# A change to a kernel

A Trainium2 kernel in raw Bass. Each change is traced through the code before it is run; then its result is given, and at the end why.

## The inputs

From the reference program:

~~~python
kernel_name = 'mk_decoder_postln_d1_seqx_r4_9ede7a'
~~~

The reference program's inputs, by name, type and shape:

~~~text
x: float32 [4, 512, 512]
fside_BxS2xS2_0: float32 [4, 512, 512]
ctx_1024: float32 [4, 512, 256]
L0_attn_Wq: float32 [512, 512]
L0_attn_bq: float32 [512]
L0_attn_Wk: float32 [512, 512]
L0_attn_bk: float32 [512]
L0_attn_Wv: float32 [512, 512]
L0_attn_bv: float32 [512]
L0_attn_Wg: float32 [512, 512]
L0_attn_bg: float32 [512]
L0_attn_Wo: float32 [512, 512]
L0_attn_bo: float32 [512]
L0_ffn_gate_w: float32 [8, 512]
L0_ffn_w1: float32 [1408, 512]
L0_ffn_w3: float32 [1408, 512]
L0_ffn_w2: float32 [512, 1408]
L0_ffn_a1: float32 [8, 16, 512]
L0_ffn_b1: float32 [8, 1408, 16]
L0_ffn_a3: float32 [8, 16, 512]
L0_ffn_b3: float32 [8, 1408, 16]
L0_ffn_a2: float32 [8, 16, 1408]
L0_ffn_b2: float32 [8, 512, 16]
~~~

## The kernel

This version passes the check below. Parts that the changes do not touch are left out, as marked.

~~~python
from contextlib import ExitStack
import concourse.bass as bass
from concourse import mybir
F32 = mybir.dt.float32
F32R = mybir.dt.float32r
BF16 = mybir.dt.bfloat16
ALU = mybir.AluOpType
ACT = mybir.ActivationFunctionType
AX = mybir.AxisListType
P = 128
B = 4
T = 512
D = 512
# ... lines 14 to 17 left out
KT = D // P
# ... lines 19 to 22 left out
LN_EPS = 1e-5
DEN_EPS = 1e-6
Q_EPS = 1e-6
# ... lines 26 to 31 stand in the diff
R = 16
LORA_SCALE = 2.0
NU = 2 * P + E
UP = 2 * D + 2 * P
DOWN = P + D
FAR = -3.0e38
N_TILES = B * FT
RING = 4
# ... lines 40 to 46 stand in the diff
    if b == 0 and (f, late) in ((5, 1), (6, 0)):
        return f - 5
    step = 2 * (f - (5 if b == 1 else 7)) + late
    return step if b + 1 < B and (2 if b == 0 else 0) <= step <= 7 else None
# ... lines 51 to 59 stand in the diff
               (WB0, WB0 + 1, UM0, UM0 + 1), (UM0 + 2, UM0 + 3))
def ring_order():
    early, beside = [], []
    def attention(b, t, *items):
        early.extend(("a", b, t, item) for item in items)
    def expert(e, which, *items):
        early.extend(("e", e, which, item) for item in items)
    def prepared(*items):
        early.extend(("p", 0, 0, item) for item in items)
    attention(0, 0, PQ, PK, PV, PG)
    attention(0, 1, PQ, PK)
    for b in range(B):
        for t in range(TT):
# ... lines 73 to 75 left out
            if b and t == 1:
                expert(b - 1, 0, RS, SS)
# ... lines 78 to 81 left out
            if b and t == 3:
                expert(b - 1, 1, RS, SS)
            if not last and (b, t) != (0, 0):
                attention(nb, nt, PK)
            if b and t == 2:
                expert(b - 1, 0, SW, WT0, WT1)
# ... lines 88 to 93 left out
            if b and t == 1:
                expert(b - 1, 0, XT0, XT1)
            if b and t == 3 and not last:
                expert(b - 1, 1, XT0)
            if b and t == 2:
                expert(b - 1, 0, *OX)
            attention(b, t, AT)
# ... lines 101 to 112 stand in the diff
    prepared(UM0, UM0 + 1, MT, UM0 + 2, UM0 + 3, WB0, WB0 + 1)
    for n in range(N_TILES):
        b, f = divmod(n, FT)
        for late in range(2):
            e, which, items = expert_beside(b, f, late) or (0, 0, ())
            beside.extend(("e", e, which, item) for item in items)
            step = prepare_phase(b, f, late)
            if step is not None:
                beside.extend(("p", b + 1, 0, item) for item in PHASE_ITEMS[step])
    return early, beside
def ring_places():
    early, beside = ring_order()
    places, count = {}, [0] * RING
    for banks, items in ((RING, early), (2, beside)):
        for n, item in enumerate(items):
            assert item not in places
            places[item] = n % banks, count[n % banks]
# ... lines 130 to 134 left out
def slot(b, t, item):
    k, before = PLACES["a", b, t, item]
    return k, before, before + 1
def expert_slot(e, which, item):
    k, before = PLACES["e", e, which, item]
    return k, before, before + 1
def aux_slot(b, item):
    return PLACES["p", b, 0, item]
def down_pieces():
    at = {}
    for b in range(B):
        first = b * FT
# ... lines 147 to 160 left out
def need(engine, semaphore, count):
    if count > 0:
        engine.wait_ge(semaphore, count)
# ... lines 164 to 167 left out
def moments(dve, stats, part, mean, var_eps, wait):
    dve.tensor_tensor(part[:, :, 0:2], stats[:, :, 1:3], stats[:, :, 4:6], ALU.add)
    wait(dve.tensor_tensor(part[:, :, 2], stats[:, :, 1], stats[:, :, 4], ALU.subtract))
    dve.tensor_scalar(mean, part[:, :, 0], 0.5, None, ALU.mult)
    dve.tensor_scalar(part[:, :, 3], part[:, :, 1], 1.0 / D, LN_EPS, ALU.mult, ALU.add)
    wait(dve.scalar_tensor_tensor(part[:, :, 4], part[:, :, 2], 0.25, part[:, :, 2], ALU.mult, ALU.mult))
    return dve.tensor_tensor(var_eps, part[:, :, 3], part[:, :, 4], ALU.add)
# ... lines 175 to 184 left out
class Region:
    def __init__(self, nc, start, size):
        self.nc, self.at, self.end = nc, start, start + size
    def take(self, name, shape, dtype=F32):
        size = 2 if dtype == BF16 else 4
        for extent in shape[1:]:
            size *= extent
        size = -(-size // 32) * 32
        assert self.at + size <= self.end, (name, self.at, size, self.end)
        tensor = self.nc.alloc_sbuf_tensor_at(name, shape, dtype, offset=self.at)
        self.at += size
        return tensor
def decoder_layer(nc, a, out):
# ... lines 198 to 203 stand in the diff
            return ctx.enter_context(nc.semaphore(name))
        def sems(name):
            return [sem(name + "1"), sem(name + "2")]
# ... lines 207 to 211 left out
        def over(size):
            first = region(size)
            return first, Region(nc, first.at, size)
        small = region(23200)
        ident = small.take("ident", [P, P])
        ident16 = small.take("ident16", [P, P], BF16)
        a_hi = small.take("a_hi", [P, KT, NU], F32R)
        a_lo = small.take("a_lo", [P, KT, NU], F32R)
        act_in = small.take("act_in", [P, TT, D // 2])
        x3_even = small.take("x3_even", [P, TT, D])
        bias_part = small.take("bias_part", [P, 2])
        stats = small.take("stats", [P, TT, 6])
        part = small.take("part", [P, TT, 5])
# ... lines 225 to 231 stand in the diff
        inverse = small.take("inverse", [P, 2, TT])
        e_stats = stats
        e_part = small.take("e_part", [P, TT, 5])
        e_mean = small.take("e_mean", [P, TT])
        e_rstd = small.take("e_rstd", [P, 3, TT])
        e_shift = e_mean
        desc = small.take("desc", [P, E])
        weight = small.take("weight", [P, 2, TT])
        before, odd = over(57344)
        x1 = before.take("x1", [P, TT, D])
        w_raw = before.take("w_raw", [P, KT, D])
# ... lines 243 to 249 stand in the diff
        qwT = before.take("qwT", [P, KT, D], BF16)
        fT_hi_odd = odd.take("fT_hi_odd", [P, KT, T], F32R)
# ... lines 252 to 262 left out
        before, after = over(16384)
# ... lines 264 to 266 left out
        before, after = over(16384)
# ... lines 268 to 270 left out
        before, after = over(32768)
# ... lines 272 to 277 left out
        before, after = over(16384)
# ... lines 279 to 291 left out
        before, after = over(16384)
# ... lines 293 to 301 left out
        before, after = over(16384)
# ... lines 303 to 309 left out
        before, after = over(8192)
# ... lines 311 to 315 left out
        before, after = over(23552)
# ... lines 317 to 343 left out
        def expert_tokens(e, i, which):
            if i:
                return w_raw
            return act_in if which else (x_tok if e == B - 1 else x1)
# ... lines 348 to 351 left out
        ring = [ctx.enter_context(nc.psum_tensor(f"ring{i}", [P, 512], F32)) for i in range(RING)]
# ... lines 353 to 358 left out
        w_loaded = [[sem(f"w_loaded{i}_{c}") for c in range(KT)] for i in range(5)]
# ... lines 360 to 364 left out
        xT_loaded = sems("xT_loaded")
# ... lines 366 to 368 left out
        filled = [sem(f"filled{i}") for i in range(RING)]
        drained = [sem(f"drained{i}") for i in range(RING)]
# ... lines 371 to 388 left out
        std_ready = sem("std_ready")
        rstd_ready = sem("rstd_ready")
# ... lines 391 to 397 stand in the diff
        s_ready = sems("s_ready")
        x_scaled = sems("x_scaled")
        w_scaled = sems("w_scaled")
        scale_ready = sems("scale_ready")
        shifted = sems("shifted")
        q_ready = sems("q_ready")
# ... lines 404 to 465 left out
        def passed(engine, semaphores, *item):
# ... lines 467 to 470 left out
        def _(sp):
# ... lines 472 to 474 left out
            for i in range(5):
                for c in range(KT):
                    if i >= 3:
                        sp.wait_ge(w_lo_ready, KT * (i - 3) + c + 1)
                    sp.dma_start(staging[i % 3][:, c, :], wT[i][bass.ts(c, P), :]).then_inc(w_loaded[i][c], 16)
# ... lines 480 to 482 left out
            def load_w(e, which):
                C = CHANNELS[which]
# ... lines 485 to 490 left out
                sp.dma_start(w_raw[:, :, 0:C], (w1, w2)[which][bass.ts(e, D), :]
                             .rearrange("(t p) d -> p t d", p=P)).then_inc(ew_loaded[which], 16)
# ... lines 493 to 509 left out
            def load_x3(b):
# ... lines 511 to 518 left out
                sp.dma_start(x3[b % 2][:, :, :], x2_dram[bass.ts(b, T), :].rearrange("(t p) d -> p t d", p=P))\
# ... lines 520 to 527 left out
            def load_b2():
                for item in (XC0 + 2, XC0 + 3):
                    passed(sp, filled, "p", 1, 0, item)
# ... lines 531 to 542 left out
                sp.dma_start(down_raw[:, n % 2, :], stream_down[n % FT, :, :]).then_inc(down_loaded[n % 2], 16)
            def store_out(b):
                for h in range(2):
# ... lines 546 to 551 stand in the diff
                if b:
# ... lines 553 to 558 stand in the diff
                    if b:
                        store_x2(b - 1)
# ... lines 561 to 597 left out
        def _(pool):
            for s in range(2):
                pool.memset(v_ext[:, s, :, DK:E1], 1.0).then_inc(v_ones_ready, 1)
            def split(b, t):
                need(pool, xhi_ready, tile_no(b, t))
                pool.tensor_tensor(xT_lo[:, t % 2, :, :], xT_raw[:, t % 2, :, :],
                                   xT_hi[:, t % 2, :, :].bitcast(F32), ALU.subtract).then_inc(xlo_ready, 1)
            def rotate(b, t):
                sin = ropes[:, 1, t, :].rearrange("p (two i) -> p two i", two=2).unsqueeze(1)\
                    .to_broadcast([P, H, 2, DK // 2])
                for i, item in enumerate((PQ, PK)):
                    k, _, done = slot(b, t, item)
                    pool.wait_ge(drained[k], done)
                    if not (tile_no(b, t) == 1):
                        need(pool, feat_ready, 2 * (tile_no(b, t) - 1) - 1 + i)
                    q4 = qk[:, bass.ts(i, D)].rearrange("p (h two i) -> p h two i", i=DK // 2, two=2)
                    b4 = rot_b[:, bass.ts(i, D)].rearrange("p (h two i) -> p h two i", i=DK // 2, two=2)
                    pool.tensor_tensor(b4, q4[:, :, ::-1, :], sin, ALU.mult).then_inc(rot_b_ready, 1)
                    if i == 0:
                        pool.tensor_tensor(rot_a[:, 0:D].rearrange("p (h i) -> p h i", i=DK),
                                           qk[:, 0:D].rearrange("p (h i) -> p h i", i=DK),
                                           ropes[:, 0, t, :].unsqueeze(1).to_broadcast([P, H, DK]), ALU.mult)\
                            .then_inc(rot_a_ready, 1)
            def residual(b, t):
                if t == 0:
                    pool.wait_ge(x_loaded, b * 16 + 16)
# ... lines 624 to 629 stand in the diff
                                   ALU.mult).then_inc(w_scaled[which], 1)
            def expert_residual(e, t):
                passed(pool, drained, "e", e, 1, OX[t])
# ... lines 633 to 648 left out
            def adapter_rows(b):
                pool.wait_ge(coef_ready, 2 * b + 2)
                if b == 1:
                    passed(pool, filled, "e", B - 1, 0, WT1)
                if b == B - 1:
                    passed(pool, filled, "e", B - 1, 1, WT0)
# ... lines 655 to 669 left out
            for b in range(B):
                for t in range(TT):
                    which, odd_tile = divmod(t, 2)
# ... lines 673 to 713 left out
        def _(act):
            for dst, src in ((bias_part[:, :], a["bias_parts"]), (att[:, :], a["bias_rows"]),
                             (gate[:, :], a["bias_pick"]), (ident[:, :], a["ident"]), (mask[:, :], a["head_mask"]),
                             (ropes[:, :, :, :], rope), (bo_bc[:, :], bo), (desc[:, :], a["descending"])):
                act.dma_start(dst, src).then_inc(consts_loaded, 16)
            def x_hi(b, t):
                need(act, xT_loaded[t % 2], 16 * (b * 2 + t // 2 + 1))
                if not (tile_no(b, t) <= 2):
                    k, _, done = slot(*ahead(b, t, -2), PG)
# ... lines 723 to 732 left out
            def qk_out(b, t, item):
                k, _, done = slot(b, t, item)
# ... lines 735 to 740 left out
            def v_out(b, t):
                k, _, done = slot(b, t, PV)
# ... lines 743 to 748 left out
            def gate_out(b, t):
                k, _, done = slot(b, t, PG)
# ... lines 751 to 754 left out
                act.activation(gate[:, :], ring[k][:, :], ACT.Tanh, scale=0.5).then_inc(drained[k], 1)
# ... lines 756 to 763 left out
            def qT_out(b, t):
                k, _, done = slot(b, t, QT)
# ... lines 766 to 769 left out
            def attT_hi(b, t):
                k, _, done = slot(b, t, AT)
                act.wait_ge(filled[k], done)
                if not (tile_no(b, t) == 1):
                    before = ahead(b, t, -1)
                    k_out, _, done = slot(*before, OUT)
# ... lines 776 to 778 left out
            def roots(e, which):
                kc = CHANNELS[which] // P
                act.wait_ge(ratio_ready[which], e + 1)
                act.activation(tiny[:, 2, 0:kc], tiny[:, 1, 0:kc], ACT.Sqrt).then_inc(root_ready[which], 1)
            def channel_rows(e, which):
                C = CHANNELS[which]
                for i, item in enumerate((RS, SS)):
                    k, _, done = expert_slot(e, which, item)
                    act.wait_ge(filled[k], done)
                    act.activation(rows[:, i, 0:C], ring[k][:, 0:C], ACT.Copy).then_inc(drained[k], 1)
# ... lines 789 to 797 left out
            def transposed_out(e, which, i):
                if (e, which) == (B - 1, 1):
                    act.wait_ge((hid_ready, z_masked)[i], (2 * 2 * FT, 4)[i])
                for j in range(CHANNELS[which] // P // 2):
                    k, _, done = expert_slot(e, which, ((XT0, XT1), (WT0, WT1))[i][j])
# ... lines 803 to 806 left out
            def scales_row(e, which):
                k, _, done = expert_slot(e, which, SW)
                act.wait_ge(filled[k], done)
                act.activation(rows[:, 0, :], ring[k][:, :], ACT.Copy).then_inc(drained[k], 1)
# ... lines 811 to 845 left out
            def x_high(b, pair):
# ... lines 847 to 854 left out
                for c in (2 * pair, 2 * pair + 1):
# ... lines 856 to 859 left out
                    act.activation(fT_hi[b % 2][:, c, :], ring[k][:, :], ACT.Copy).then_inc(fT_hi_ready, 1)
# ... lines 861 to 863 left out
            def rows_high(b, pair):
# ... lines 865 to 871 left out
                for a in (2 * pair, 2 * pair + 1):
                    k, before = aux_slot(b, UM0 + a)
                    act.wait_ge(filled[k], before + 1)
                    act.activation(umT_hi[b % 2][:, a, :], ring[k][:, :], ACT.Copy).then_inc(um_hi_ready, 1)
# ... lines 876 to 884 left out
            def weight_out(b, a):
# ... lines 886 to 889 left out
                act.activation(weightT[b % 2][:, a, :], ring[k][:, :], ACT.Copy).then_inc(drained[k], 1)
# ... lines 891 to 925 left out
            for b in range(B):
                for t in range(TT):
                    which, odd_tile = divmod(t, 2)
# ... lines 929 to 1054 left out
        def _(dve):
# ... lines 1056 to 1063 left out
            dve.tensor_copy(ident16[:, :], ident[:, :]).then_inc(ident16_ready, 1)
# ... lines 1065 to 1073 left out
            dve.scalar_tensor_tensor(bias_hl[:, :], att[:, :], bias_part[:, 1:2], feat[:, 0:D],
                                     ALU.mult, ALU.add).then_inc(bias_ready, 1)
            for i in (2, 3):
                weight_low(i)
            def rotated_sum(b, t, i):
# ... lines 1079 to 1081 left out
                if i:
                    k, _, done = slot(b, t, PK)
# ... lines 1084 to 1096 left out
            def mask_state(b, t, c):
                dve.wait_ge(s_updated, 2 * (tile_no(b, t) - 1) + c + 1)
                need(dve, num_ready, 2 * (tile_no(b, t) - 1))
                dve.tensor_tensor(s_bd[:, c, :, :].rearrange("p (a g) n -> p a g n", a=2),
                                  s_ps[:, :, 0:2 * GE].rearrange("p a (g n) -> p a g n", g=2),
                                  mask[:, :].unsqueeze(1).unsqueeze(1).to_broadcast([P, 2, 2, GE]),
                                  ALU.mult).then_inc(s_masked, 1)
            def attend(b, t):
                need(dve, num_ready, 2 * tile_no(b, t))
                n4 = n_ps[:, :, 0:2 * GE].rearrange("p a (h e) -> p a h e", e=E1)
                dve.tensor_scalar(rden[:, 0, :].rearrange("p (a h) -> p a h", a=2), n4[:, :, :, DK],
                                  DEN_EPS, 2.0, ALU.add, ALU.mult).then_inc(den_ready, 1)
                k, _, done = slot(b, t, PG)
                dve.wait_ge(drained[k], done)
                if not (tile_no(b, t) == 1):
                    before = ahead(b, t, -1)
                    k, _, done = slot(*before, AT)
                    dve.wait_ge(filled[k], done)
                for a in range(2):
                    half = bass.ts(a, D // 2)
                    dve.scalar_tensor_tensor(att[:, half].rearrange("p (h e) -> p h e", e=DK),
                                             gate[:, half].rearrange("p (h e) -> p h e", e=DK), 1.0,
                                             n4[:, a, :, 0:DK], ALU.add, ALU.mult).then_inc(gated, 1)
                need(dve, den_ready, tile_no(b, t))
                dve.reciprocal(rden[:, 1, :], rden[:, 0, :]).then_inc(rden_ready, 1)
                need(dve, rden_ready, tile_no(b, t))
                need(dve, gated, 2 * tile_no(b, t))
                att3 = att[:, :].rearrange("p (h e) -> p h e", e=DK)
                dve.tensor_tensor(att3, att3, rden[:, 1, :].unsqueeze(2).to_broadcast([P, H, DK]), ALU.mult)\
                    .then_inc(att_ready, 1)
            def attT_lo(b, t):
                k, _, _ = slot(b, t, AT)
                need(dve, att_hi_ready, tile_no(b, t))
                dve.tensor_tensor(att_lo[:, :, :], ring[k][:, :].rearrange("p (g t) -> p g t", g=KT),
                                  att_hi[:, :, :].bitcast(F32), ALU.subtract).then_inc(drained[k], 1)
            def add_residual(b, t):
                k, _, done = slot(b, t, OUT)
                dve.wait_ge(filled[k], done)
                need(dve, xres_ready, tile_no(b, t))
                dve.tensor_tensor(x_tok[:, t, :], ring[k][:, :], x_tok[:, t, :], ALU.add).then_inc(drained[k], 1)
                dve.wait_ge(drained[k], done)
                dve.bn_stats(stats[:, t, :], x_tok[:, t, :]).then_inc(stats_ready, 1)
            def waiter(semaphore, before):
                level = [0]
                def wait(ins):
                    level[0] += 1
# ... lines 1143 to 1149 stand in the diff
                    .then_inc(var_ready, 1)
            def normalise(b):
                dve.wait_ge(std_ready, b + 1)
                dve.reciprocal(rstd[:, 2, :], rstd[:, 1, :]).then_inc(rstd_ready, 1)
# ... lines 1154 to 1156 left out
                for t in range(TT):
                    dve.tensor_scalar((x_tok if b == B - 1 else x1)[:, t, :], x_tok[:, t, :], mean[:, t:t + 1],
# ... lines 1159 to 1191 stand in the diff
            def scale_tokens(e, which):
                C = CHANNELS[which]
                if which == 0 and e:
                    dve.wait_ge(x2_stored, 32 * e)
                passed(dve, drained, "e", e, which, RS)
                dve.tensor_tensor(scaled(e, 0, which), expert_tokens(e, 0, which)[:, :, 0:C],
                                  rows[:, 0, 0:C].unsqueeze(1).to_broadcast([P, TT, C]),
                                  ALU.mult).then_inc(x_scaled[which], 1)
            def quantise(e, which, i):
                row_scale(e, which, i)
# ... lines 1202 to 1208 stand in the diff
                dve.tensor_scalar(scale[:, i, :], row_max[:, i, :], Q_EPS, 1.0 / QMAX, ALU.max, ALU.mult)\
                    .then_inc(scale_ready[which], 1)
                dve.wait_ge(scale_ready[which], 2 * e + i + 1)
                link(dve.reciprocal(inverse[:, i, :], scale[:, i, :]))
            def round_rows(e, which, i):
                out = scaled(e, i, which)
                for t in range(TT):
                    dve.tensor_scalar(out[:, t, :], out[:, t, :], inverse[:, i, t:t + 1], ROUND,
                                      ALU.mult, ALU.add).then_inc(shifted[which], 1)
            def linear_out(e, which, tiles=range(TT)):
                passed(dve, drained, "e", e, which, SW)
                for t in tiles:
                    k, _, done = expert_slot(e, which, OX[t])
                    dve.wait_ge(filled[k], done)
                    dve.scalar_tensor_tensor(gu[:, t, :], ring[k][:, :], scale[:, 0, t:t + 1], rows[:, 0, :],
                                             ALU.mult, ALU.mult).then_inc(drained[k], 1)
            def activated(e):
                dve.wait_ge(silu_ready, e + 1)
                dve.tensor_tensor(act_in[:, :, :], sl[:, :, 0:D // 2], gu[:, :, D // 2:D], ALU.mult)\
# ... lines 1228 to 1236 left out
            def expert_shift(e):
                dve.wait_ge(e_std_ready, e + 1)
                dve.reciprocal(e_rstd[:, 2, :], e_rstd[:, 1, :]).then_inc(e_rstd_ready, 1)
                dve.wait_ge(e_rstd_ready, 2 * e + 1)
                dve.scalar_tensor_tensor(e_shift[:, :], e_mean[:, :], -1.0, e_rstd[:, 2, :],
                                         ALU.mult, ALU.mult).then_inc(e_rstd_ready, 1)
# ... lines 1243 to 1248 left out
            def adapters_out(b, pair):
                for t in (2 * pair, 2 * pair + 1):
# ... lines 1251 to 1254 left out
                    dve.tensor_copy(ax[:, t, :], ring[k][:, 0:NU]).then_inc(drained[k], 1)
# ... lines 1256 to 1264 left out
            def choose_first(b):
# ... lines 1266 to 1268 left out
                link = waiter(step_done, b * 12)
# ... lines 1270 to 1272 left out
            def choose_second(b):
                link = waiter(step_done, b * 12 + 6)
# ... lines 1275 to 1298 left out
            def token_weights(b):
# ... lines 1300 to 1305 left out
                dve.reciprocal(weight[:, 0, :], soft[:, 2, :]).then_inc(weight_ready, 1)
                dve.wait_ge(weight_ready, 3 * b + 2)
                dve.tensor_tensor(weight[:, 1, :], soft[:, 1, :], weight[:, 0, :], ALU.mult).then_inc(weight_ready, 1)
# ... lines 1309 to 1358 left out
            def normalise_out(b):
                dve.wait_ge(y_std_ready, b + 1)
                dve.reciprocal(y_rstd[:, 2, :], y_rstd[:, 1, :]).then_inc(y_rstd_ready, 1)
                dve.wait_ge(y_rstd_ready, b + 1)
                for t in range(TT):
                    dve.tensor_scalar(x3[b % 2][:, t, :], x3[b % 2][:, t, :], y_mean[:, t:t + 1], y_rstd[:, 2, t:t + 1],
                                      ALU.subtract, ALU.mult).then_inc(out_normed, 1)
# ... lines 1366 to 1373 left out
                .then_inc(a_lo_ready, 1)
            def section(b, t):
# ... lines 1376 to 1388 stand in the diff
                    scale_tokens(b - 1, 1)
                    quantise(b - 1, 1, 0)
                attend(b, t)
                rotated_sum(*following(b, t), 0)
                if expert and odd_tile:
# ... lines 1394 to 1399 left out
                if expert and t == 3:
                    round_rows(b - 1, 1, 1)
# ... lines 1402 to 1409 stand in the diff
                features(*following(b, t), 1)
                if expert and t == 0:
# ... lines 1412 to 1443 left out
                normalise(b)
            for b in range(B):
# ... lines 1446 to 1451 stand in the diff
                    normalise(b)
                    if b:
                        expert_shift(b - 1)
# ... lines 1455 to 1464 stand in the diff
                    expert_variance(B - 2)
                    channel_ratio(B - 1, 0)
# ... lines 1467 to 1484 left out
                if (b, f, late) == (0, 9, 1):
                    dve.wait_ge(b2_hi_ready, 1)
# ... lines 1487 to 1495 stand in the diff
                    channel_scale(B - 1, 1)
                if (b, f, late) == (2, 2, 1):
# ... lines 1498 to 1554 left out
        def _(pe):
            def project(b, t, item):
                k, free, _ = slot(b, t, item)
# ... lines 1558 to 1560 left out
                need(pe, drained[k], free)
                first = tile_no(b, t) == 1
# ... lines 1563 to 1574 left out
            def q_transposed(b, t):
                k, free, _ = slot(b, t, QT)
                need(pe, feat_ready, 2 * tile_no(b, t) - 1)
                need(pe, drained[k], free)
# ... lines 1579 to 1581 left out
            def update_state(b, t, c):
                if c == 0:
                    k, _, done = slot(b, t, PV)
# ... lines 1585 to 1588 left out
                for g in range(NG):
                    first = t == 0 and c == 0 and g % 2 == 0
                    last = pe.matmul(s_ps[:, g // 2, (g % 2) * GE:(g % 2 + 1) * GE],
                                     feat[rows_c, D + g * P:D + (g + 1) * P],
                                     v_ext[rows_c, t % 2, g * GH:(g + 1) * GH, :].rearrange("p h e -> p (h e)"),
                                     start=first, stop=True, skip_group_check=True)
                last.then_inc(s_updated, 1)
            def numerators(b, t):
                need(pe, s_masked, 2 * tile_no(b, t))
                k, _, done = slot(b, t, QT)
                pe.wait_ge(drained[k], done)
                need(pe, gated, 2 * (tile_no(b, t) - 1))
                need(pe, den_ready, tile_no(b, t) - 1)
# ... lines 1602 to 1608 left out
            def att_transposed(b, t):
                k, free, _ = slot(b, t, AT)
                need(pe, att_ready, tile_no(b, t))
                need(pe, drained[k], free)
                for g in range(NG):
                    last = pe.transpose(ring[k][:, bass.ts(g, P)], att[:, bass.ts(g, P)], ident[:, :])
                last.then_inc(filled[k], 1)
            def output(b, t):
                k, free, _ = slot(b, t, OUT)
                k_at, _, done = slot(b, t, AT)
                pe.wait_ge(drained[k_at], done)
                need(pe, drained[k], free)
                for c in range(KT):
                    if tile_no(b, t) == 1:
                        pe.wait_ge(w_lo_ready, KT * 4 + c + 1)
                    last = matmul_split(pe, ring[k][:, :], att_hi[:, c, :], att_lo[:, c, :],
# ... lines 1625 to 1637 stand in the diff
                    k, free, _ = expert_slot(e, which, item)
                    pe.wait_ge(s_ready[which], e + 1)
                    need(pe, drained[k], free)
                    for c in range(C // P):
                        last = pe.transpose(ring[k][:, bass.ts(c, P)],
                                            tiny[:, 3 - i, c:c + 1].to_broadcast([P, P]), ident[:, :])
                    last.then_inc(filled[k], 1)
            def transposed(e, which, i):
                pairs = CHANNELS[which] // P // 2
                for j in range(pairs):
                    pe.wait_ge(q_ready[which], (2 * e + i) * pairs + j + 1)
                    k, free, _ = expert_slot(e, which, ((XT0, XT1), (WT0, WT1))[i][j])
                    need(pe, drained[k], free)
                    half = ring[k][:, :].bitcast(BF16).rearrange("p (c t m) -> p c t m", c=2, t=TT)
                    for c in range(2):
                        for t in range(TT):
                            last = pe.transpose(half[:, c, t, :], q[i][:, t, bass.ts(2 * j + c, P)],
                                                ident16[:, :])
                    last.then_inc(filled[k], 1)
            def weight_scales(e, which):
                k, free, _ = expert_slot(e, which, SW)
                pe.wait_ge(scale_ready[which], 2 * e + 2)
                need(pe, drained[k], free)
                for c in range(KT):
                    last = pe.transpose(ring[k][:, bass.ts(c, P)], scale[:, 1, c:c + 1].to_broadcast([P, P]),
                                        ident[:, :])
                last.then_inc(filled[k], 1)
            def linear(e, which, tiles=range(TT)):
                kc = CHANNELS[which] // P
                for items in ((XT0, XT1), (WT0, WT1)):
                    for j in range(kc // 2):
                        passed(pe, drained, "e", e, which, items[j])
                for t in tiles:
                    k, free, _ = expert_slot(e, which, OX[t])
                    need(pe, drained[k], free)
# ... lines 1673 to 1814 left out
            def section(b, t):
                which, odd_tile = divmod(t, 2)
# ... lines 1817 to 1930 left out
def host_arrays(inputs):
# ... lines 1932 to 1939 left out
    rope[:, 1] = np.concatenate([-sin, sin], axis=1).reshape(TT, P, DK).transpose(1, 0, 2)
    halves = np.arange(D).reshape(H, DK // 2, 2).transpose(0, 2, 1).reshape(D)
    rows_of = {c: halves if c in "qk" else np.arange(D) for c in "qkvgo"}
    mask = np.zeros((P, GH, E1), np.float32)
    for j in range(GH):
        mask[j * DK:(j + 1) * DK, j] = 1.0
    bias_rows = np.zeros((P, D), np.float32)
    bias_parts = np.zeros((P, 2), np.float32)
    bias_pick = np.zeros((P, 4, P), np.float32)
    for i, c in enumerate("qkvg"):
        for r in range(2):
            bias_rows[32 * i + r] = inputs[f"L0_attn_b{c}"][rows_of[c]]
            bias_parts[32 * i + r, r] = 1.0
            bias_pick[32 * i + r, i] = 1.0
    ffn = {k[7:]: np.asarray(v) for k, v in inputs.items() if k.startswith("L0_ffn")}
    stream_up = np.empty((FT, P, UP), np.float32)
    stream_down = np.empty((FT, P, DOWN), np.float32)
    for i, w in enumerate(("w1", "w3")):
        stream_up[:, :, i * D:(i + 1) * D] = ffn[w].reshape(FT, P, KT, P).transpose(0, 3, 2, 1).reshape(FT, P, D)
    for i, w in enumerate(("b1", "b3")):
        stream_up[:, :, 2 * D + i * P:2 * D + (i + 1) * P] = \
            ffn[w].transpose(0, 2, 1).reshape(P, FT, P).transpose(1, 0, 2)
    stream_down[:, :, 0:P] = ffn["a2"].reshape(P, FT, P).transpose(1, 2, 0)
    stream_down[:, :, P:] = ffn["w2"].T.reshape(FT, P, D)
    return dict(
        stream_up=stream_up, stream_down=stream_down,
        a13g=np.concatenate([ffn["a1"].reshape(P, D), ffn["a3"].reshape(P, D), ffn["gate_w"]]).T.copy(),
        b2T=np.ascontiguousarray(ffn["b2"].transpose(0, 2, 1).reshape(P, D)),
        descending=np.ascontiguousarray(np.broadcast_to(np.arange(E, 0, -1, dtype=np.float32), (P, E))),
        xT=np.ascontiguousarray(x.T), x=x,
        wT=np.stack([inputs[f"L0_attn_W{c}"][rows_of[c]].T for c in "qkvgo"]),
        bias_rows=bias_rows, bias_parts=bias_parts, bias_pick=bias_pick.reshape(P, 4 * P),
# ... lines 1972 to 1977 stand in the diff
    from concourse.bass_utils import run_bass_kernel_spmd
    nc = bacc.Bacc("TRN2", target_bir_lowering=False, num_devices=1, dynamic_dma_scratch_size=2048)
    arrays = host_arrays(inputs)
# ... lines 1981 to 1985 left out
    return r.results[0]["out"].reshape(B, T, D)
~~~

## The check

Each version is built for the chip and then run in the instruction-level simulator with its race detector on. The run must end, and the outputs must be finite and agree with the reference within bounds. A version can fail by a data race, a semaphore race, a deadlock, NaN or inf, wrong values, a read of memory that it has not written, or a refusal by the build. The simulator fills memory that was never written with NaN and refuses most reads of bytes that still belong to an earlier tile.

## Change 1, to the kernel above

~~~diff
--- before.py
+++ after.py
@@ -26,6 +26,8 @@
 QMAX = 127.0
 ROUND = 1.5 * 2.0 ** 23
 CHANNELS = (D, D // 2)
+CHUNKS = (D // P, D // 2 // P)
+COLUMNS = (0, 1, 4, 2, 3, 5)
 F = 1408
 FT = F // P
 E = 8
@@ -40,7 +42,7 @@
 CONSTS = 16 * 8
 LAST = (B - 1, TT - 1)
 QT, PQ, PK, PV, AT, PG, OUT = ("qT", "q", "k", "v", "attT", "gate", "out")
-MX, MW, RS, SS, XT0, XT1, SW, WT0, WT1 = ("amax_x", "amax_w", "1/s", "s", "xT0", "xT1", "w_scale", "wT0", "wT1")
+MX, RS, SS, XT0, XT1, SW, WT0, WT1 = ("amax_x", "1/s", "s", "xT0", "xT1", "w_scale", "wT0", "wT1")
 OX = tuple(f"out{t}" for t in range(TT))
 XC0, U0, UM0, MT, WB0 = 0, 4, 8, 12, 13
 def prepare_phase(b, f, late):
@@ -51,9 +53,9 @@
 def expert_beside(b, f, late):
     return {
         (0, 0, 0): (2, 1, (SW, WT0)), (0, 0, 1): (2, 1, OX[:2]), (0, 1, 0): (2, 1, OX[2:]),
-        (0, 1, 1): (3, 0, (MX, MW)), (0, 2, 1): (3, 0, (RS, SS)), (0, 5, 0): (3, 0, (XT0, XT1)),
+        (0, 1, 1): (3, 0, (MX,)), (0, 2, 1): (3, 0, (RS, SS)), (0, 5, 0): (3, 0, (XT0, XT1)),
         (0, 6, 0): (3, 0, (SW,)), (0, 6, 1): (3, 0, (WT0, WT1)), (0, 7, 0): (3, 0, OX[:2]), (0, 7, 1): (3, 0, OX[2:]),
-        (2, 1, 0): (3, 1, (MX, MW)), (2, 2, 0): (3, 1, (RS, SS)), (2, 3, 1): (3, 1, (XT0,)),
+        (2, 1, 0): (3, 1, (MX,)), (2, 2, 0): (3, 1, (RS, SS)), (2, 3, 1): (3, 1, (XT0,)),
         (2, 4, 0): (3, 1, (SW, WT0)), (2, 4, 1): (3, 1, OX[:2]), (2, 5, 0): (3, 1, OX[2:]),
     }.get((b, f, late))
 PHASE_ITEMS = ((XC0, XC0 + 1), (XC0 + 2, XC0 + 3), (U0, U0 + 1), (U0 + 2, U0 + 3), (), (MT,),
@@ -101,12 +103,12 @@
             if not last:
                 attention(nb, nt, PG)
             if b and t == 0:
-                expert(b - 1, 0, MX, MW)
+                expert(b - 1, 0, MX)
             attention(b, t, OUT)
             if (b, t) == (B - 1, TT - 2):
                 prepared(XC0 + 2, XC0 + 3)
             if b and t == 2:
-                expert(b - 1, 1, MX, MW)
+                expert(b - 1, 1, MX)
             if b and t == 3 and not last:
                 expert(b - 1, 1, SW, WT0, *OX)
     expert(B - 2, 1, XT0)
@@ -198,6 +200,7 @@
     x2_dram = nc.dram_tensor("x2_scratch", (B * T, D), F32, kind="Internal").ap()
     x1_dram = nc.dram_tensor("x1_scratch", (T, D), F32, kind="Internal").ap()
     xT, x, wT, rope, bo, w1, w2 = (a[name] for name in ("xT", "x", "wT", "rope", "bo", "w1", "w2"))
+    w1T, w2T = a["w1T"], a["w2T"]
     stream_up, stream_down, out_dram = a["stream_up"], a["stream_down"], out
     with ExitStack() as ctx:
         def sem(name):
@@ -225,7 +228,7 @@
         mean = small.take("mean", [P, TT])
         rstd = small.take("rstd", [P, 3, TT])
         rden = small.take("rden", [P, 2, H])
-        amax = small.take("amax", [P, 2, KT])
+        amax = small.take("amax", [P, KT])
         tiny = small.take("tiny", [P, 4, KT])
         row_max = small.take("row_max", [P, 2, TT])
         scale = small.take("scale", [P, 2, TT])
@@ -243,7 +246,9 @@
         qx = before.take("qx", [P, TT, D], BF16)
         qw = before.take("qw", [P, TT, D], BF16)
         scaled_x = before.take("scaled_x", [P, TT, D])
-        top = before.take("top", [P, 2, D])
+        top = before.take("top", [P, D])
+        top_w = before.take("top_w", [P, B, sum(CHUNKS)])
+        inv_top_w = before.take("inv_top_w", [P, B, sum(CHUNKS)])
         rows = before.take("rows", [P, 2, D])
         scaled_w = before.take("scaled_w", [P, TT, D])
         qxT = before.take("qxT", [P, KT, T], BF16)
@@ -391,7 +396,9 @@
         normed = sem("normed")
         ew_loaded = sems("ew_loaded")
         x_top_ready = sems("x_top_ready")
-        w_top_ready = sems("w_top_ready")
+        columns_loaded = [sem(f"columns_loaded{j}") for j in range(len(COLUMNS))]
+        columns_done = sem("columns_done")
+        floored = sem("floored")
         small_done = sem("small_done")
         ratio_ready = sems("ratio_ready")
         root_ready = sems("root_ready")
@@ -546,6 +553,16 @@
                     sp.wait_ge(out_normed, b * TT + 2 * h + 2)
                     sp.dma_start(out_dram[bass.ds(b * T + h * 2 * P, 2 * P), :].rearrange("(t p) d -> p t d", p=P),
                                  x3[b % 2][:, 2 * h:2 * h + 2, :]).then_inc(out_stored, 16)
+            def load_columns(j):
+                if j < B:
+                    if j:
+                        sp.wait_ge(columns_done, COLUMNS.index(j - 1) + 1)
+                    dst, part = scaled_w[:, :, :], w1T[bass.ts(j, D), :]
+                else:
+                    if j > B:
+                        sp.wait_ge(columns_done, COLUMNS.index(j - 1) + 1)
+                    dst, part = scaled_x[:, :, :], w2T[bass.ts(j - B, D), :]
+                sp.dma_start(dst, part.rearrange("(c p) o -> p c o", p=P)).then_inc(columns_loaded[j], 16)
             for b in range(B):
                 if b == B - 1:
                     load_x2(0)
@@ -553,6 +570,9 @@
                     load_w(b - 1, 1)
                 if b < B - 1:
                     load_w(b, 0)
+                    if b == 0:
+                        for j in COLUMNS:
+                            load_columns(j)
                     sp.wait_ge(normed, b * TT + TT)
                     sp.dma_start(x_tok[:, :, :], x[bass.ts(b + 1, T), :]
                                  .rearrange("(t p) d -> p t d", p=P)).then_inc(x_loaded, 16)
@@ -624,6 +644,7 @@
                 pool.tensor_tensor(x_tok[:, t, :], x_tok[:, t, :], bo_bc[:, :], ALU.add).then_inc(xres_ready, 1)
             def scale_weights(e, which):
                 C = CHANNELS[which]
+                pool.wait_ge(ew_loaded[which], 16 * e + 16)
                 passed(pool, drained, "e", e, which, SS)
                 pool.tensor_tensor(scaled(e, 1, which), w_raw[:, :, 0:C],
                                    rows[:, 1, 0:C].unsqueeze(1).to_broadcast([P, TT, C]),
@@ -1143,7 +1164,7 @@
                     ins.then_inc(semaphore, 1)
                     need(dve, semaphore, before + level[0])
                 return wait
-            LINKED = 7
+            LINKED = 5
             def variance(b):
                 dve.wait_ge(stats_ready, b * TT + TT)
                 moments(dve, stats, part, mean[:, :], rstd[:, 0, :], waiter(moment_ready, b * 2))\
@@ -1159,33 +1180,45 @@
                                       rstd[:, 2, t:t + 1], ALU.subtract, ALU.mult).then_inc(normed, 1)
             def linked(e, which, first):
                 return waiter(small_done, (e * 2 + which) * LINKED + first)
-            def channel_top(e, which, i):
+            def weight_columns(j):
+                dve.wait_ge(columns_loaded[j], 16)
+                if j < B:
+                    dve.tensor_reduce(top_w[:, j, 0:CHUNKS[0]], scaled_w[:, :, :], AX.X, ALU.max,
+                                      apply_absolute_value=True).then_inc(columns_done, 1)
+                else:
+                    e = 2 * (j - B)
+                    dve.tensor_reduce(top_w[:, e:e + 2, CHUNKS[0]:], scaled_x[:, :, :]
+                                      .rearrange("p (e c) o -> p e c o", e=2), AX.X, ALU.max,
+                                      apply_absolute_value=True).then_inc(columns_done, 1)
+            def inverse_columns():
+                dve.wait_ge(columns_done, len(COLUMNS))
+                dve.tensor_scalar(top_w[:, :, :], top_w[:, :, :], Q_EPS, None, ALU.max).then_inc(floored, 1)
+                dve.wait_ge(floored, 1)
+                dve.reciprocal(inv_top_w[:, :, :], top_w[:, :, :]).then_inc(floored, 1)
+            def channel_top(e, which):
                 C = CHANNELS[which]
-                if i == 0 and which == 0:
+                if which == 0:
                     dve.wait_ge(normed, e * TT + TT)
                 if (e, which) == (B - 1, 1):
                     for i_h in range(2):
                         dve.wait_ge(h_ready[i_h], 2 * 2 * FT)
-                if i == 1:
-                    dve.wait_ge(ew_loaded[which], 16 * e + 16)
-                dve.tensor_reduce(top[:, i, 0:C], expert_tokens(e, i, which)[:, :, 0:C].rearrange("p t c -> p c t"),
-                                  AX.X, ALU.max, apply_absolute_value=True).then_inc((x_top_ready, w_top_ready)[i][which], 1)
+                dve.tensor_reduce(top[:, 0:C], expert_tokens(e, 0, which)[:, :, 0:C].rearrange("p t c -> p c t"),
+                                  AX.X, ALU.max, apply_absolute_value=True).then_inc(x_top_ready[which], 1)
             def channel_ratio(e, which):
-                C, kc = CHANNELS[which], CHANNELS[which] // P
-                link = linked(e, which, 0)
-                for i, item in enumerate((MX, MW)):
-                    k, _, done = expert_slot(e, which, item)
-                    dve.wait_ge(filled[k], done)
-                    dve.tensor_reduce(amax[:, i, 0:kc], ring[k][:, 0:C].rearrange("p (c t) -> p c t", t=P),
-                                      AX.X, ALU.max).then_inc(drained[k], 1)
-                    dve.wait_ge(drained[k], done)
-                link(dve.tensor_scalar(amax[:, :, 0:kc], amax[:, :, 0:kc], Q_EPS, None, ALU.max))
-                link(dve.reciprocal(tiny[:, 0, 0:kc], amax[:, 1, 0:kc]))
-                dve.tensor_tensor(tiny[:, 1, 0:kc], amax[:, 0, 0:kc], tiny[:, 0, 0:kc], ALU.mult)\
+                C, kc = CHANNELS[which], CHUNKS[which]
+                first = CHUNKS[0] * which
+                k, _, done = expert_slot(e, which, MX)
+                dve.wait_ge(filled[k], done)
+                dve.tensor_reduce(amax[:, 0:kc], ring[k][:, 0:C].rearrange("p (c t) -> p c t", t=P),
+                                  AX.X, ALU.max).then_inc(drained[k], 1)
+                dve.wait_ge(drained[k], done)
+                dve.wait_ge(floored, 2)
+                dve.scalar_tensor_tensor(tiny[:, 1, 0:kc], amax[:, 0:kc], Q_EPS,
+                                         inv_top_w[:, e, first:first + kc], ALU.max, ALU.mult)\
                     .then_inc(ratio_ready[which], 1)
             def channel_scale(e, which):
                 kc = CHANNELS[which] // P
-                link = linked(e, which, 2)
+                link = linked(e, which, 0)
                 dve.wait_ge(root_ready[which], e + 1)
                 link(dve.tensor_scalar(tiny[:, 2, 0:kc], tiny[:, 2, 0:kc], Q_EPS, None, ALU.max))
                 dve.reciprocal(tiny[:, 3, 0:kc], tiny[:, 2, 0:kc]).then_inc(s_ready[which], 1)
@@ -1202,7 +1235,7 @@
                 round_rows(e, which, i)
             def row_scale(e, which, i):
                 out = scaled(e, i, which)
-                link = linked(e, which, 3 + 2 * i)
+                link = linked(e, which, 1 + 2 * i)
                 dve.wait_ge((x_scaled, w_scaled)[i][which], e + 1)
                 link(dve.tensor_reduce(row_max[:, i, :], out, AX.X, ALU.max,
                                        apply_absolute_value=True))
@@ -1376,13 +1409,15 @@
                 which, odd_tile = divmod(t, 2)
                 expert = b > 0
                 if expert and t == 0:
-                    channel_top(b - 1, 0, 0)
+                    channel_top(b - 1, 0)
                 if expert and t == 1:
                     scale_tokens(b - 1, 0)
                     row_scale(b - 1, 0, 0)
                 mask_state(b, t, 1)
-                if expert and t == 0:
-                    channel_top(b - 1, 0, 1)
+                if b == 0:
+                    weight_columns(t)
+                if b == 0 and odd_tile:
+                    weight_columns(B + which)
                 if expert and t == 1:
                     round_rows(b - 1, 0, 0)
                 if expert and t == 3:
@@ -1402,8 +1437,7 @@
                 rotated_sum(*following(b, t), 1)
                 if expert and t == 2:
                     activated(b - 1)
-                    channel_top(b - 1, 1, 0)
-                    channel_top(b - 1, 1, 1)
+                    channel_top(b - 1, 1)
                 if expert and t == 0:
                     channel_ratio(b - 1, 0)
                 features(*following(b, t), 0)
@@ -1446,6 +1480,8 @@
                 for t in range(TT):
                     if (b, t) != LAST:
                         section(b, t)
+                if b == 0:
+                    inverse_columns()
                 if b < B - 1:
                     if b:
                         expert_variance(b - 1)
@@ -1455,10 +1491,9 @@
             last_section(*LAST)
             def beside(b, f, late):
                 if (b, f, late) == (0, 0, 0):
-                    channel_top(B - 1, 0, 0)
+                    channel_top(B - 1, 0)
                 if (b, f, late) == (0, 0, 1):
                     linear_out(B - 2, 1, range(0, 2))
-                    channel_top(B - 1, 0, 1)
                 if (b, f, late) == (0, 1, 0):
                     linear_out(B - 2, 1, range(2, 4))
                 if (b, f, late) == (0, 1, 1):
@@ -1487,9 +1522,7 @@
                     dve.tensor_tensor(b2_lo[:, :], b2_raw, b2_hi[:, :].bitcast(F32), ALU.subtract)\
                         .then_inc(b2_lo_ready, 1)
                 if (b, f, late) == (2, 0, 0):
-                    channel_top(B - 1, 1, 0)
-                if (b, f, late) == (2, 0, 1):
-                    channel_top(B - 1, 1, 1)
+                    channel_top(B - 1, 1)
                 if (b, f, late) == (2, 1, 0):
                     channel_ratio(B - 1, 1)
                 if (b, f, late) == (2, 1, 1):
@@ -1625,13 +1658,12 @@
                                         w_hi[4][:, c, :], w_lo[4][:, c, :], c == 0, c == KT - 1)
                 last.then_inc(filled[k], 1)
             def maxima(e, which):
-                for i, item in enumerate((MX, MW)):
-                    k, free, _ = expert_slot(e, which, item)
-                    pe.wait_ge((x_top_ready, w_top_ready)[i][which], e + 1)
-                    need(pe, drained[k], free)
-                    for c in range(CHANNELS[which] // P):
-                        last = pe.transpose(ring[k][:, bass.ts(c, P)], top[:, i, bass.ts(c, P)], ident[:, :])
-                    last.then_inc(filled[k], 1)
+                k, free, _ = expert_slot(e, which, MX)
+                pe.wait_ge(x_top_ready[which], e + 1)
+                need(pe, drained[k], free)
+                for c in range(CHUNKS[which]):
+                    last = pe.transpose(ring[k][:, bass.ts(c, P)], top[:, bass.ts(c, P)], ident[:, :])
+                last.then_inc(filled[k], 1)
             def channel_rows(e, which):
                 C = CHANNELS[which]
                 for i, item in enumerate((RS, SS)):
@@ -1972,6 +2004,8 @@
         bo=np.ascontiguousarray(np.broadcast_to(inputs["L0_attn_bo"], (P, D))),
         w1=np.ascontiguousarray(inputs["fside_BxS2xS2_0"].reshape(B * D, D)),
         w2=np.ascontiguousarray(inputs["ctx_1024"].reshape(B * D, D // 2)),
+        w1T=np.ascontiguousarray(inputs["fside_BxS2xS2_0"].transpose(0, 2, 1).reshape(B * D, D)),
+        w2T=np.ascontiguousarray(inputs["ctx_1024"].transpose(0, 2, 1).reshape(B * D // 2, D)),
         rope=rope, head_mask=mask.reshape(P, GE), ident=np.eye(P, dtype=np.float32))
 def kernel(**inputs):
     import concourse.bacc as bacc
~~~

### Trace

1. The hunks, in the diff's order.
 - Constants: `CHUNKS` = (4, 2), `COLUMNS` = (0, 1, 4, 2, 3, 5); the ring item `MW` goes.
 - `expert_beside`, `ring_order`: `(MX, MW)` becomes `(MX,)`.
 - `w1T`, `w2T`: new DRAM inputs.
 - SBUF: `amax` is [P, KT]. `top` is [P, D]. `top_w` and `inv_top_w`, [P, 4, 6], are taken after `top` in `before`.
 - Semaphores: `columns_loaded[6]`, `columns_done` and `floored` in; `w_top_ready` out.
 - SP: `load_columns` into `scaled_w` and `scaled_x` at b == 0.
 - Pool: `scale_weights` waits on `ew_loaded`.
 - DVE: `LINKED` 7 to 5; `weight_columns`, `inverse_columns` new; `channel_top`, `channel_ratio` changed; call sites moved.
 - PE: `maxima` fills one item.
 - Host: two transposed arrays.

2. Column handshake. DVE at b = 0 runs `weight_columns(t)`, plus `weight_columns(B + which)` for odd t. So t = 0 does 0; t = 1 does 1, 4; t = 2 does 2; t = 3 does 3, 5. This is `COLUMNS`. SP waits before reuse: j = 1 for `columns_done` 1, j = 2 for 2, j = 3 for 4, j = 5 for 3. Each count means that the previous reader of the same buffer is done. Each load has its own semaphore waited at 16, so no two transfers share a count.

3. Can SP block DVE in a cycle? Its largest wait is 4, met at t = 2. After the loop SP waits `normed, b * TT + TT`, already later than all of b = 0's tiles, so nothing behind that line was needed sooner. No cycle is visible. Whether other start-up buffers alias `scaled_w` or `scaled_x` lies in omitted lines and is not decided here.

4. Values. `w1T` is [e, channel, out] flattened, and "(c p) o -> p c o" puts channel c*128+p on partition p; the free-axis max over o gives [P, 4]. For `w2T` one load has 512 rows, two experts of 256 channels; "p (e c) o" with e = 2 gives [P, 2, 2], written to `top_w[:, e:e + 2, 4:]`. j = 4 fills experts 0 and 1, j = 5 fills 2 and 3. All 24 columns are written before `columns_done` reaches 6, and `inverse_columns` waits for 6.

5. Same-engine hazards. The floor increments `floored` to 1, the reciprocal waits for 1 and raises it to 2, and `channel_ratio` waits for 2. In `channel_ratio` the reduce into `amax` increments `drained[k]` and `dve.wait_ge(drained[k], done)` precedes the read. `scalar_tensor_tensor` with immediate `Q_EPS`, max then mult, on SBUF fp32 is an ordinary VectorE form. It floors x and multiplies by the floored weight's reciprocal, as before.

6. `LINKED`. Remaining links: one in `channel_scale` (index 0), two per i in `row_scale`/`quantise` (1, 2 and 3, 4). Five in all, matching `LINKED = 5` and `linked(e, which, 1 + 2 * i)`.

7. Ring. `maxima` fills only `MX`, `channel_ratio` drains only `MX`, and both lists lost `MW`. PE still waits `need(pe, drained[k], free)`. Removing an item pairs a later one with an older occupant, so no new ring wait is tighter.

8. Removed weight wait. `channel_top(.., 1)` used to wait `ew_loaded`; the remaining reader of `w_raw`, Pool's `scale_weights`, now waits `ew_loaded[which]` at 16 * e + 16. Closed. It also waits for `SS` drained, far behind the b = 0 reads of `scaled_w`.

9. Space in `before`, in bytes: x1 8192, w_raw 16384, qx 20480, qw 24576, scaled_x 32768, top 34816, `top_w` (96) 34912, `inv_top_w` (96) 35008, rows 39104, scaled_w 47296, qxT 51392, qwT 55488. The limit is 57344; the earlier total was exactly 57344. It fits.

10. Lifetime of `inv_top_w`. It is written once, after b = 0 of attention, and last read by `channel_ratio(B - 1, 1)` at (b, f, late) = (2, 1, 0) in the feed-forward part. For e = 3, which = 1 the columns are [:, 3, 4:6], bytes 34912 + 88 = 35000 to 35008. All other buffers of `before` except `top_w` are refilled for each expert. Is the region theirs throughout?

11. It is not. `before, odd = over(57344)` makes `odd` a second region on the same bytes, and `fT_hi_odd` is taken at its start. These are the buffers of odd batches (`fT_hi[b % 2]`, `umT_hi[b % 2]`, `weightT[b % 2]`, `x3[b % 2]`). Batch 1 is prepared at b = 0: `prepare_phase(0, 5, 1)` is step 0, and f = 8 to 10 give steps 2 to 7. Expert (3, 0) ends at (0, 7, 1), and expert (3, 1) starts at (2, 0, 0), so batch 1 sits exactly in the gap.

12. Does `odd` reach byte 35000? Its remaining takes are in omitted lines. Known shapes: fT_hi 8192; umT_hi with a from 0 to 3 of 512 fp32, 8192; `x3` odd 8192; weightT with 512 columns per a. The low halves are further candidates. The printed waits support it: `channel_top(B - 1, 1)`, whose own write is only `top`, waits `h_ready[i_h]` at 2 * 2 * FT, the end of batch 1's up stage, and `transposed_out(3, 1, i)` waits `hid_ready` and `z_masked` before writing qxT and qwT at the far end. Those guards make sense only if batch 1's buffers cover the region well beyond `top`. The exact tenant of 35000 is not printed.

13. Consequence. Batch 1's preparation overwrites `inv_top_w`, and nothing recomputes it: `inverse_columns` runs once, under `if b == 0`. `floored` stays at 2, so the read at (2, 1, 0) passes and takes batch 1's data as 1/amax of the weights. Is this also a race? The overwrite comes after expert (3, 0)'s use and before `h_ready` reaches its count, and DVE waits for that count before the read. The order is fixed, so the contents are wrong without a race.

14. What follows numerically. The ratio feeds `ACT.Sqrt`, then the floor `Q_EPS`. With zeros, or with gate weights small enough to take the ratio to 1e-12 or below, s becomes 1e-6 on many channels; x is multiplied by 1e6 there and w shrunk to nothing, so int8 rounding loses almost all of expert 3's second product. With negative contents the square root would be undefined, perhaps NaN. The Trainium skill does not say what Sqrt gives for a negative input.

15. Shifted neighbours: rows, scaled_w, qxT, qwT moved down by 1856 bytes, into space whose old tenants were written earlier in the chain. ACT already waits for `hid_ready` before `z_masked`. Nothing more is shown there.

16. Weighing. Handshake, counts, shapes and ring are sound. The one fault found is a long-lived table in memory lent to odd batches. It is deterministic and ordered, so it is forecast as wrong values in the last batch; NaN is the next likely form, and the hidden takes of `odd` are the remaining doubt.

Verdict before the run: it gives wrong values (chance of passing: 20 in 100).

### Result

The version read memory that it had not written, or went out of bounds.

~~~text
RuntimeError: Attempt to read data for sbuf tensor inv_top_w_78 (id: 35) accessed memory that's potentially conflicting with
  - umT_lo_odd_87 (line 196, 
~~~

## Trying a fix

Steps 10 to 13 found it: bytes 35000 to 35008 of `inv_top_w` (id: 35) are lent out before expert (3, 1) reads them. The message names the tenant, `umT_lo_odd_87`, declared through line 196, and is cut there. Those two columns need storage outside `before`; row 0 of `tiny` is free.

~~~diff
--- before.py
+++ after.py
@@ -1196,4 +1196,5 @@
                 dve.wait_ge(floored, 1)
                 dve.reciprocal(inv_top_w[:, :, :], top_w[:, :, :]).then_inc(floored, 1)
+                dve.reciprocal(tiny[:, 0, 0:CHUNKS[1]], top_w[:, B - 1, CHUNKS[0]:]).then_inc(floored, 1)
             def channel_top(e, which):
                 C = CHANNELS[which]
@@ -1213,7 +1214,10 @@
                                   AX.X, ALU.max).then_inc(drained[k], 1)
                 dve.wait_ge(drained[k], done)
-                dve.wait_ge(floored, 2)
+                dve.wait_ge(floored, 3)
+                inverse_top = inv_top_w[:, e, first:first + kc]
+                if (e, which) == (B - 1, 1):
+                    inverse_top = tiny[:, 0, 0:kc]
                 dve.scalar_tensor_tensor(tiny[:, 1, 0:kc], amax[:, 0:kc], Q_EPS,
-                                         inv_top_w[:, e, first:first + kc], ALU.max, ALU.mult)\
+                                         inverse_top, ALU.max, ALU.mult)\
                     .then_inc(ratio_ready[which], 1)
             def channel_scale(e, which):
~~~

The read at (2, 1, 0) now takes `tiny` row 0, in `small`; after the change no printed line writes that row otherwise. Earlier reads of `inv_top_w` precede batch 1's preparation. `floored` ends at 3, which every reader awaits, and no space is added. Left-out code that uses row 0, or a conflict from the buffers shifted by 1856 bytes that this error hid, remains possible; both seem less likely than a pass. Chance of passing: 83 in 100.

The patched version read memory that it had not written, or went out of bounds.

~~~text
RuntimeError: Attempt to read data for sbuf tensor x3_odd_88 (id: 45) accessed memory that's potentially conflicting with
  - qxT_81 (line 196, 
~~~

### A second try, on top of the first

The first fault is gone: the run passes `inv_top_w`, and another fault of change 1, hidden behind it, now shows. A read of `x3_odd_88` (id: 45) meets bytes written as `qxT_81`, declared through line 196; the message is cut there. Halving `top` frees 2048 bytes and the two tables take 192, so every later buffer starts 1856 bytes lower. `qxT` moved from 49152 to 47296. Five odd buffers of 8192 bytes likely precede `x3_odd`, putting it at 40960 to 49152. Expert (3, 1) fills `qxT` at (2, 3, 1), while batch 1's `x3_odd` is likely still wanted. Step 15 let this shift through. The repair can give `rows`, `scaled_w`, `qxT` and `qwT` their old addresses; skipping 1856 bytes once, before `rows`, does that for all four.

~~~diff
--- before.py
+++ after.py
@@ -250,4 +250,5 @@
         top_w = before.take("top_w", [P, B, sum(CHUNKS)])
         inv_top_w = before.take("inv_top_w", [P, B, sum(CHUNKS)])
+        before.at += 4 * D - 2 * 4 * B * sum(CHUNKS)
         rows = before.take("rows", [P, 2, D])
         scaled_w = before.take("scaled_w", [P, TT, D])
~~~

The skip is 2048 - 192 = 1856 bytes: `rows` returns to 36864, `scaled_w` to 40960, `qxT` to 49152 and `qwT` to 53248, and the total is again exactly 57344, so `take` accepts it. `qxT` then ends its overlap with the likely place of `x3_odd`. The column loads now land 1856 bytes higher in `scaled_w`, which could meet a start-up buffer in left-out lines. That risk is small beside restoring the passing layout. Chance of passing: 86 in 100.

The patched version passed the check.

The run confirms both repairs together; the patched version was not run on a chip. It cures both faults: expert (3, 1) reads its ratio columns from `tiny`, and the later buffers regain their former addresses. It gives up the space saved by the smaller `top`: 1856 bytes lie unused. The skip was not run alone. The place of `x3_odd` and its remaining use were guesses at left-out lines, which the pass fits but does not show.

## Why change 1 failed

The deciding rule is the check's own: the simulator refuses most reads of bytes that still belong to an earlier tile, and this read of `inv_top_w` is among them. Before the change, `channel_top` recomputed each expert's weight maxima shortly before their use, so no weight maximum had to outlive batch 1's preparation. The message gives no instruction, but the first patch moved only the read in `channel_ratio(B - 1, 1)` out of `inv_top_w`, and the refusal of that tensor went away. `dve.wait_ge(floored, 2)` still passed there, since a count guards order and not ownership.

The second fault falls under the same rule. Tensors laid over the same bytes are safe only at addresses whose uses do not overlap in time. The old, larger `top` kept `qxT` clear of a buffer still to be read; shrinking it moved `qxT` although no line of `qxT` changed.

The writes of `umT_lo_odd` are not printed. If `umT_lo_odd` is written over those columns before that read, as the first message indicates, a chip would be harmed too: another buffer's data would enter the ratio. By the same reasoning the second overlap would likely put rounded expert data where batch 1's values are read.

The trace in hindsight. Steps 10 to 13 reached the first cause; the forecast kind of failure was wrong. Step 11's "exactly in the gap" is false by its own numbers: batch 1's preparation starts at (0, 5, 1), before expert (3, 0) ends at (0, 7, 1). What matters is that it starts after that expert's ratio at (0, 1, 1). Step 13 says the read "passes and takes batch 1's data", but the check refuses most "reads of bytes that still belong to an earlier tile", this one among them, so the refusal comes before any value reaches an output. Step 16 ranked wrong values and NaN without testing that rule.

Step 14 guessed "gate weights". The tenant is `umT_lo_odd`, by its name the low part of a split, so its values were not known to be positive; no run shows the numbers.

Step 15 noticed the shift of 1856 bytes and dismissed it with "Nothing more is shown there". The second run refused a read because of `qxT`, and the run with the old addresses restored passed. Step 16's "The one fault found" therefore missed a second one.

Step 7's reason holds inside one list: the item `banks` places earlier is the same as before or an older one, and a new bank number alone tightens nothing. It does not cover the handover from `early` to `beside`. `early` loses six items, which shifts its last items by two of the four banks, so the first `beside` items can follow other occupants than before; the step did not count this. The patched version keeps that ring change and passes. Step 9's byte sums hold.

To carry over. When a change adds a table written once and read much later, check that no tensor laid over the same bytes is written between the write and the last read. When it resizes a tensor in a shared region, check the new address of each later tensor against the overlaid ones too. If an overlap is found, apply the checker's rule on reads of another tile's bytes before predicting wrong values.
